# A change to a kernel

A Trainium2 kernel in raw Bass. Each change is traced through the code before it is run; then its result is given, and at the end why.

## The inputs

From the reference program:

~~~python
kernel_name = 'mk_dlrm_tower_d1_rec_r8_4ed4d6'
~~~

The reference program's inputs, by name, type and shape:

~~~text
r_dense_features: float32 [2048, 128]
ids: int32 [2048, 26]
tbl_0: float32 [12500, 128]
tbl_1: float32 [1000, 128]
tbl_2: float32 [1250, 128]
tbl_3: float32 [1000, 128]
tbl_4: float32 [1000, 128]
tbl_5: float32 [1000, 128]
tbl_6: float32 [1000, 128]
tbl_7: float32 [12500, 128]
tbl_8: float32 [12500, 128]
tbl_9: float32 [125000, 128]
tbl_10: float32 [1000, 128]
tbl_11: float32 [1250, 128]
tbl_12: float32 [1000, 128]
tbl_13: float32 [12500, 128]
tbl_14: float32 [1000, 128]
tbl_15: float32 [1250, 128]
tbl_16: float32 [1000, 128]
tbl_17: float32 [1000, 128]
tbl_18: float32 [12500, 128]
tbl_19: float32 [12500, 128]
tbl_20: float32 [1000, 128]
tbl_21: float32 [12500, 128]
tbl_22: float32 [12500, 128]
tbl_23: float32 [1000, 128]
tbl_24: float32 [1250, 128]
tbl_25: float32 [1000, 128]
W_top1: float32 [607, 512]
b_top1: float32 [512]
W_top2: float32 [512, 256]
b_top2: float32 [256]
W_top3: float32 [256, 1]
~~~

## The kernel

This version passes the check below. Lines that stand in the diff are not repeated here, as marked.

~~~python
from contextlib import ExitStack
from itertools import accumulate
import concourse.bass as bass
from concourse import mybir
# ... lines 5 to 11 stand in the diff
COLUMNS = GATHERED + ONE_HOT
CH = 256
NCH = B // CH
TILES = CH // 128
GROUPS = CH // 4
FW = F + 1
KT = 8
KP = ROWS // KT
SPLIT = KP // 16 * 16
# ... lines 21 to 37 stand in the diff
TR_SLOTS = TILES * TR_HALF
PAIRS = (NO + 1) // 2
# ... lines 40 to 79 stand in the diff
    return i % ROW_RING, landed
def wait(eng, sem, value):
    if value > 0:
        eng.wait_ge(sem, value)
def dlrm_tower(nc, dense_t, ids_gather, ids_one_hot, tables, w1_dense, w1_z, w2, b2, w3, out):
    f32, f32r, i32 = mybir.dt.float32, mybir.dt.float32r, mybir.dt.int32
    ALU, ACT = mybir.AluOpType, mybir.ActivationFunctionType
    ctx = ExitStack()
    with ctx:
        def sb(name, shape, dt=f32):
            return ctx.enter_context(nc.sbuf_tensor(name, shape, dt))
        def banks(name, n):
            return [ctx.enter_context(nc.psum_tensor(f"{name}{i}", [128, 512], f32)) for i in range(n)]
        def sem(name):
            return ctx.enter_context(nc.semaphore(name))
        ident = sb("ident", [128, 128])
        first_row = sb("first_row", [128, 1])
        table_hi = sb("table_hi", [128, NO, KT, D], f32r)
        table_lo = sb("table_lo", [128, NO, KT, D], f32r)
        idx = sb("idx", [128, NCH * TILES * NG], i32)
        rows = sb("rows", [128, ROW_RING, TR_TABLES, D])
        idb = sb("idb", [128, ID_RING, 2, CH], i32)
        one_hot = sb("one_hot", [128, OH_RING, CH], f32r)
# ... lines 103 to 141 stand in the diff
        oh_used = sem("oh_used")
        t_done = sem("t_done")
        et_copied = sem("et_copied")
# ... lines 145 to 153 stand in the diff
        h1_hi_done = sem("h1_hi_done")
        h1_split = sem("h1_split")
        h2_sums = sem("h2_sums")
        h2_done = sem("h2_done")
        y_sums = sem("y_sums")
        y_copied = sem("y_copied")
        y_out = sem("y_out")
        waits_apart = sem("waits_apart")
        block = ctx.enter_context(nc.Block())
        def apart(eng):
            eng.sem_inc(waits_apart, 1)
        def et_tile(tile):
# ... lines 166 to 181 stand in the diff
                c, i = divmod(pair, PAIRS)
                before, half = divmod(pair - ID_RING, PAIRS)
                wait(sp, oh_ready, (before * NO + min(2 * half + 2, NO)) * KT)
                n = min(2, NO - 2 * i)
                src = ids_one_hot[c:c + 1, 2 * i:2 * i + n, :]
                sp.dma_start(idb[:, pair % ID_RING, 0:n, :], src.broadcast_to([128, n, CH]))\
                    .then_inc(idb_in[pair % ID_RING], 16)
            def load_dense(c):
                wait(sp, xt_copied, c - 1)
                wait(sp, x_split, c - 1)
                sp.dma_start(xt[c % 2][:, :], dense_t[:, c * CH:(c + 1) * CH]).then_inc(xt_in[c % 2], 16)
            first = TILES * NG
            sp.dma_start(idx[:, 0:first], ids_gather[:, 0:first]).then_inc(idx_in[0], 16)
            load_ids(0)
            for n, f in enumerate(ONE_HOT):
                if n >= STAGES:
                    sp.wait_ge(table_lo_done, n - STAGES + 1)
                src = tables[f].rearrange("(p k) d -> p k d", k=KT)
                sp.dma_start(table[n][0:SPLIT], src[0:SPLIT]).then_inc(table_in[n], 16)
# ... lines 201 to 226 stand in the diff
            nc.gpsimd.iota(first_row[:, :], [[0, 1]], base=0, channel_multiplier=KT,
                           allow_small_or_imprecise_dtypes=True).then_inc(consts, 1)
            pool.wait_ge(consts, 2)
            nc.gpsimd.affine_select(out=ident[:, :], in_=ident[:, :], compare_op=ALU.not_equal, fill=1.0,
                                    base=0, pattern=[[-1, 128]], channel_multiplier=1).then_inc(consts, 1)
            pool.wait_ge(idx_in[0], 16)
            for i in range(NCH * TR_SLOTS):
                if i == TR_SLOTS:
                    pool.wait_ge(idx_in[1], 16)
                wait(pool, t_done, i - ROW_RING + 1)
                apart(pool)
                tile, j = divmod(i, TR_HALF)
                for n in range(SIZES[j]):
                    k = FIELD_AT[j] + n
                    nc.gpsimd.indirect_dma_start(
# ... lines 242 to 247 stand in the diff
                act.wait_ge(table_in[n], 32)
                nc.scalar.copy(table_hi[0:KP, n], table[n][0:KP]).then_inc(table_hi_done, 1)
            for n in range(STAGES):
                table_hi_part(n)
            for kind, c, n in PLAN:
                if kind == "O" and n == 0:
                    wait(act, g_done, (c - 1) * G_BANKS + G_BANKS // 2)
                    if c == 1:
                        act.wait_ge(table_lo_done, NO)
# ... lines 257 to 269 stand in the diff
                    last.then_inc(et_copied, 1)
                if kind == "O" and c == 0 and n + STAGES < NO:
                    table_hi_part(n + STAGES)
# ... lines 273 to 279 stand in the diff
                    bank = n // 2
# ... lines 281 to 303 stand in the diff
                        nc.scalar.activation(h1_parts[0][:, 2 * half:2 * half + 2, :],
                                             m_ps[half][:, :].rearrange("p (m b) -> p m b", m=2), ACT.Relu)\
                            .then_inc(h1_hi_done, 1)
                if kind == "M":
                    act.wait_ge(h2_sums, c + 1)
                    wait(act, y_out, c * 16)
                    for m in range(2):
                        last = nc.scalar.activation(h2[:, m, :], m_ps[0][:, m * CH:(m + 1) * CH], ACT.Relu,
                                                    bias=b2s[:, m:m + 1])
                    last.then_inc(h2_done, 1)
                if kind == "Y":
                    act.wait_ge(y_sums, c + 1)
                    nc.scalar.copy(y, m_ps[1][0:1, 0:CH]).then_inc(y_copied, 1)
                    act.wait_ge(y_copied, c + 1)
                    act.dma_start(out[:, c * CH:(c + 1) * CH], y).then_inc(y_out, 16)
            act.wait_ge(y_out, NCH * 16)
        @block.vector
        def _(dve):
            for bank in g_ps:
                nc.vector.memset(bank[:, 0:G_GROUPS * F], 0.0).then_inc(g_cleared, 1)
            def split_parts(parts, src, hi_done, count, done):
                hi, lo = parts
                nc.vector.tensor_copy(hi, src).then_inc(hi_done, 1)
                dve.wait_ge(hi_done, count)
                nc.vector.tensor_tensor(lo, src, hi.bitcast(f32), ALU.subtract).then_inc(done, 1)
            def table_lo_part(n):
                dve.wait_ge(table_hi_done, n + 1)
                nc.vector.tensor_tensor(table_lo[0:KP, n], table[n][0:KP], table_hi[0:KP, n].bitcast(f32),
                                        ALU.subtract).then_inc(table_lo_done, 1)
            def build(unit):
                c, n = divmod(unit, NO)
                pair = c * PAIRS + n // 2
                if n % 2 == 0:
                    dve.wait_ge(idb_in[pair % ID_RING], (pair // ID_RING + 1) * 16)
                for k in range(KT):
                    at = unit * KT + k
                    wait(dve, oh_used, at - OH_RING + 1)
                    nc.vector.tensor_scalar(one_hot[0:KP, at % OH_RING, :], idb[0:KP, pair % ID_RING, n % 2, :],
                                            first_row[0:KP, 0:1], float(k), ALU.subtract, ALU.is_equal)\
# ... lines 343 to 384 stand in the diff
                        hi, lo = [t[:, 2 * half:2 * half + 2, :] for t in h1_parts]
                        nc.vector.scalar_tensor_tensor(lo, m_ps[half][:, :].rearrange("p (m b) -> p m b", m=2), 0.0,
                                                       hi.bitcast(f32), ALU.max, ALU.subtract).then_inc(h1_split, 1)
# ... lines 388 to 396 stand in the diff
                        rhs = zt_parts[b][:, k - 1, :] if k else x_parts[b][:, :]
                        last = nc.tensor.matmul(m_ps[m // 2][:, m % 2 * CH:(m % 2 + 1) * CH],
                                                w1_parts[a][:, k, m * 128:(m + 1) * 128], rhs,
                                                start=k == m % 2 == 0 and (a, b) == (0, 0),
                                                stop=k == KZ and m % 2 == 1 and (a, b) == (0, 1))
# ... lines 402 to 418 stand in the diff
                        for part in (table_hi, table_lo):
                            last = nc.tensor.matmul(ps[:, n % 2 * CH:(n % 2 + 1) * CH], part[0:KP, n, k, :],
                                                    one_hot[0:KP, at % OH_RING, :], start=k == 0 and part is table_hi,
                                                    stop=k == KT - 1 and part is table_lo)
                        last.then_inc(oh_used, 1)
                if kind == "G":
                    bank = n // 2
                    if c == 0 and n == 0:
                        pe.wait_ge(g_cleared, 2)
                    if n % (G_STEPS // 2) == 0:
                        slot = (n // (G_STEPS // 2) + 1) * TR_HALF - 1
                        pe.wait_ge(et_copied, max(EMPTIED["T", c, slot], EMPTIED["O", c, (NO - 1) // 2 * 2]) + 1)
                        pe.wait_ge(xt_copied, c + 1)
                    if n % 2 == 0:
                        wait(pe, g_copied, c * G_BANKS + bank - 1)
                    e = et_tile(TILES * c + n // (G_STEPS // 2))
# ... lines 435 to 468 stand in the diff
                    pe.wait_ge(x_split, c + 1)
                    wait(pe, h1_split, 2 * c)
# ... lines 471 to 477 stand in the diff
                        for k in range(4):
                            if m == 0 and k == 0:
                                pe.wait_ge(h1_split, 2 * c + 1)
                            if m == 0 and k == 2:
                                pe.wait_ge(h1_split, 2 * c + 2)
                            for a, b in ((0, 0), (1, 0), (0, 1)):
                                last = nc.tensor.matmul(m_ps[0][:, m * CH:(m + 1) * CH],
                                                        w2_parts[a][:, k, m * 128:(m + 1) * 128],
                                                        h1_parts[b][:, k, :],
                                                        start=k == 0 and (a, b) == (0, 0),
                                                        stop=k == 3 and (a, b) == (0, 1))
                    last.then_inc(h2_sums, 1)
                if kind == "Y":
                    pe.wait_ge(h2_done, c + 1)
                    for k in range(H2 // 128):
                        last = nc.tensor.matmul(m_ps[1][0:1, 0:CH], w3s[:, k:k + 1], h2[:, k, :],
                                                start=k == 0, stop=k == H2 // 128 - 1)
                    last.then_inc(y_sums, 1)
def kernel(**inputs):
    import numpy as np
    import concourse.bacc as bacc
    from concourse.bass_utils import run_bass_kernel_spmd
    nc = bacc.Bacc("TRN2", target_bir_lowering=False, num_devices=1)
    arrays = {}
    def give(name, a):
        a = np.ascontiguousarray(a)
# ... lines 504 to 516 stand in the diff
        give("ids_one_hot", one_hot),
        [give(f"tbl_{f}_in", np.asarray(inputs[f"tbl_{f}"])) for f in range(F)],
        give("w1_dense", np.concatenate([w1[:D], w1[D + F + NPAIR:]])),
        give("w1_z", w1_z),
        give("w2", np.asarray(inputs["W_top2"])),
        give("b2", np.asarray(inputs["b_top2"]).reshape(H2 // 128, 128).T),
        give("w3", np.asarray(inputs["W_top3"]).reshape(H2 // 128, 128).T),
    ]
    out = nc.dram_tensor("out", (1, B), mybir.dt.float32, kind="ExternalOutput").ap()
    dlrm_tower(nc, *args, out)
    r = run_bass_kernel_spmd(nc, [arrays], core_ids=[0])
    return r.results[0]["out"].reshape(B, 1)
~~~

## The check

Each version is built for the chip and then run in the instruction-level simulator with its race detector on. The run must end, and the outputs must be finite and agree with the reference within bounds. A version can fail by a data race, a semaphore race, a deadlock, NaN or inf, wrong values, a read of memory that it has not written, or a refusal by the build. The simulator fills memory that was never written with NaN and refuses most reads of bytes that still belong to an earlier tile. The race detector takes semaphore waits and drains, with what follows from them, as order. Queue order serves between TensorE's matmuls and transposes, except in the row-tile case below; on another engine it does not order a compute instruction's write after an earlier compute instruction's read, whatever the distance. It also counts as data races, when nothing orders them, two engines on one PSUM bank and 32-partition quadrant, reads included; two matmuls from different row tiles of one tiling mode into one bank and quadrant; and two Pool instructions in which different Q7 cores both read or both write the same 16 partitions, the cores being counted from each operand's start partition. A wait on an engine's compute instruction covers its earlier compute instructions. Most reads of SBUF or PSUM bytes last written under another tensor's name are refused, padding included.

## Change 1, to the kernel above

~~~diff
--- before.py
+++ after.py
@@ -5,7 +5,7 @@
 B, F, D = 2048, 26, 128
 H1, H2 = 512, 256
 NPAIR = F * (F - 1) // 2
-ONE_HOT = (1, 3, 4, 5, 6, 10, 12, 14, 16)
+ONE_HOT = (1, 3, 4, 5, 6, 10, 12, 14, 16, 17)
 ROWS = 1000
 GATHERED = tuple(f for f in range(F) if f not in ONE_HOT)
 NO, NG = len(ONE_HOT), len(GATHERED)
@@ -21,17 +21,18 @@
 TILE_W = 128 * FW
 ET_TILES = 3
 PHASE = [(step[0], int(step[1:])) for step in (
-    "T0 G4 G5 O5 T1 G6 G7 X0 O6 T2 A0 A1 O7 T3 A2 A3 O8 Z0 Z1 K0 T4 Z2 K1 "
-    "T5 G0 G1 K2 T6 G2 G3 T7 O0 T8 O1 M0 O2 T9 O3 Y0 O4").split()]
+    "T0 O5 G4 G5 O6 G6 G7 T1 X0 O7 D0 D1 O8 T2 Z0 D2 K0 O9 T3 D3 D4 D5 Z1 K1 G0 G1 T4 D6 O0 G2 G3 D7 O1 T5 D8 "
+    "O2 Z2 T6 K2 O3 T7 O4 M0 Y0").split()]
 AHEAD = 5
+LAST_SP, LAST_ACT, LAST_POOL = (0, 1), (2,), (3,)
 G_STEPS = 8
 def later(kind, n):
     if kind == "O" and n < AHEAD:
         return 1
-    return -1 if kind in "AZXKMY" or kind == "G" and n >= G_STEPS // 2 else 0
-PLAN = [(kind, p + later(kind, n), n) for p in range(-1, NCH + 1) for kind, n in PHASE
+    return -1 if kind in "DZXKMY" or kind == "G" and n >= G_STEPS // 2 else 0
+PLAN = [(kind, p + later(kind, n), n) for p in range(-1, NCH + 2) for kind, n in PHASE
         if 0 <= p + later(kind, n) < NCH]
-SIZES = (4, 4, 3, 3, 3)
+SIZES = (4, 4, 4, 4)
 FIELD_AT = list(accumulate(SIZES, initial=0))
 TR_TABLES = max(SIZES)
 TR_HALF = len(SIZES)
@@ -40,40 +41,36 @@
 G_BANKS = 4
 G_GROUPS = GROUPS // G_BANKS
 ID_RING = 2
-OH_RING = 16
+OH_RING = 12
 ROW_RING = 6
-STAGES = 4
+STAGES = 5
 def ends_pair(n):
     return n % 2 == 1 or n == NO - 1
 STARTED = [x for x in PLAN if x[0] == "T" or x[0] == "O" and x[2] % 2 == 0]
 SLOT = {x: i for i, x in enumerate(STARTED)}
 EMPTIED = {(kind, c, n - n % 2 if kind == "O" else n): i for i, (kind, c, n) in enumerate(
     x for x in PLAN if x[0] == "T" or x[0] == "O" and ends_pair(x[2]))}
-A_BANKS = -(-F // 8)
-PACKS = [(i // 8, (i, i + 2), i // 4 * 4 + 1 + i % 2) for i in range(F - 2) if i % 4 < 2] + \
-    [(A_BANKS - 1, (i,), i + 1) for i in (F - 2, F - 1)]
-PACK_AT = list(accumulate([len(cols) * (FW - f) for _, cols, f in PACKS], initial=0))
-KZ = -(-PACK_AT[-1] // 128)
+BLOCKS = ((6, 4, 0, 0), (14, 4, 0, 80), (10, 4, 1, 0), (0, 2, 1, 64), (22, 2, 1, 116), (24, 2, 1, 124),
+          (2, 2, 2, 0), (4, 2, 2, 48), (18, 4, 2, 92))
+KZ = 3
 ZW = KZ * 128
-A_USES = A_BANKS + KZ
-W_LOADS = 16 * (KZ + 5)
-W_READY = 3 + 2 * (1 + KZ)
+W_READY = 1 + 2 * (KZ + 2)
+BIAS_ROW = ZW - 1
+QUARTERS = 4
+ET_BANKS = 4
+LANDED = [16 * QUARTERS * sum(block[2] == part for block in BLOCKS) for part in range(KZ)]
 def z_inputs():
-    rows = []
-    for _, cols, f in PACKS:
-        for i in cols:
-            for j in range(f, FW):
+    rows = [-1] * ZW
+    for i0, n, part, at in BLOCKS:
+        for j in range(i0 + 1, FW):
+            for i in range(i0, i0 + n):
+                r = part * 128 + at + (j - i0 - 1) * n + i - i0
                 if j == F:
-                    rows.append(D + COLUMNS[i])
+                    rows[r] = D + COLUMNS[i]
                 elif j > i:
                     a, b = sorted((COLUMNS[i], COLUMNS[j]))
-                    rows.append(D + F + a * (F - 1) - a * (a - 1) // 2 + b - a - 1)
-                else:
-                    rows.append(-1)
-    return rows + [-1] * (ZW - len(rows))
-def a_use(c, i):
-    use = c * A_USES + i
-    return use % 2, use // 2 + 1
+                    rows[r] = D + F + a * (F - 1) - a * (a - 1) // 2 + b - a - 1
+    return rows
 def rows_use(c, n):
     i = c * TR_SLOTS + n
     landed = sum(16 * SIZES[j % TR_HALF] for j in range(i % ROW_RING, i + 1, ROW_RING))
@@ -103,39 +100,41 @@
         xt = [sb(f"xt{i}", [128, CH]) for i in range(2)]
         et = sb("et", [128, ET_TILES * TILE_W])
         gram = sb("gram", [128, GROUPS * F])
-        spare = et[:, (ET_TILES - 1) * TILE_W:]
-        staging = [spare[:, n * KT * D:(n + 1) * KT * D] for n in range(STAGES - 1)] + [gram[:, 0:KT * D]]
-        table = [staging[n % STAGES].rearrange("p (k d) -> p k d", k=KT) for n in range(NO)]
-        raw = [n for n in range(NO) if n % STAGES < STAGES - 1]
-        w2_raw = staging[raw[-2] % STAGES]
-        w1_late = staging[raw[-1] % STAGES]
-        w1_again = w1_late[:, 0:H1]
-        z = sb("z", [128, 4, ZW])
+        zt_raw = sb("zt_raw", [128, KZ, CH])
         x_parts = [sb(f"x_{part}", [128, CH], f32r) for part in ("hi", "lo")]
         zt_parts = [sb(f"zt_{part}", [128, KZ, CH], f32r) for part in ("hi", "lo")]
         h1_parts = [sb(f"h1_{part}", [128, H1 // 128, CH], f32r) for part in ("hi", "lo")]
         h2 = sb("h2", [128, H2 // 128, CH])
         y = h2[0:1, 0, :]
+        spare = et[:, (ET_TILES - 1) * TILE_W:]
+        raw = sb("raw", [128, 1024])
+        W = KT * D
+        staging = [spare[:, 0:W], spare[:, W:2 * W], spare[:, 2 * W:3 * W], gram[:, 0:W]] + \
+            [raw[:, i * W:(i + 1) * W] for i in range(STAGES - 4)]
+        table = [staging[n % STAGES].rearrange("p (k d) -> p k d", k=KT) for n in range(NO)]
+        flat_h2, flat_z = [t[:, :, :].rearrange("p a b -> p (a b)") for t in (h2, zt_raw)]
+        w1_raw = [flat_h2, flat_z[:, 0:H1], raw[:, 0:H1], spare[:, W:W + H1]]
+        w1_again = raw[:, H1:2 * H1]
+        w2_raw = spare[:, 0:W]
         w1_parts = [sb(f"w1_{part}", [128, 1 + KZ, H1], f32r) for part in ("hi", "lo")]
-        flat_z = z[:, :, :].rearrange("p a b -> p (a b)")
-        w1_raw = [flat_z[:, i * H1:(i + 1) * H1] for i in range(KZ)] + [w1_late[:, H1:2 * H1]]
         w2_parts = [sb(f"w2_{part}", [128, H1 // 128, H2], f32r) for part in ("hi", "lo")]
         w3s = sb("w3s", [128, H2 // 128])
         b2s = sb("b2s", [128, H2 // 128])
-        et_ps = banks("et_ps", 2)
+        et_ps = banks("et_ps", ET_BANKS)
         g_ps = banks("g_ps", 2)
-        a_ps = banks("a_ps", 2)
         m_ps = banks("m_ps", 2)
         idx_in = [sem(f"idx_in{i}") for i in range(2)]
         idb_in = [sem(f"idb_in{i}") for i in range(ID_RING)]
         table_in = [sem(f"table_in{n}") for n in range(NO)]
         xt_in = [sem(f"xt_in{i}") for i in range(2)]
-        w_in = sem("w_in")
+        w_in = [sem(f"w_in{i}") for i in range(KZ + 3)]
         consts = sem("consts")
         table_hi_done = sem("table_hi_done")
         table_lo_done = sem("table_lo_done")
         w_ready = sem("w_ready")
-        z_cleared = sem("z_cleared")
+        one_set = sem("one_set")
+        z_in = [sem(f"z_in{n}") for n in range(KZ)]
+        z_in_late = [sem(f"z_in_late{n}") for n in range(KZ)]
         g_cleared = sem("g_cleared")
         rows_in = [sem(f"rows_in{j}") for j in range(ROW_RING)]
         oh_ready = sem("oh_ready")
@@ -145,9 +144,8 @@
         xt_copied = sem("xt_copied")
         g_done = sem("g_done")
         g_copied = sem("g_copied")
-        a_done = sem("a_done")
-        a_free = [sem(f"a_free{i}") for i in range(2)]
         zt_hi_done = sem("zt_hi_done")
+        zt_split = sem("zt_split")
         x_hi_done = sem("x_hi_done")
         x_split = sem("x_split")
         h1_sums = sem("h1_sums")
@@ -166,16 +164,16 @@
             return et[:, tile % ET_TILES * TILE_W:(tile % ET_TILES + 1) * TILE_W]
         def et_fields(tile, f, n):
             return et_tile(tile).rearrange("d (b f) -> d f b", f=FW)[:, f:f + n, :]
-        def z_pieces(n, a_bank):
-            for at, (bank, cols, f) in zip(PACK_AT, PACKS):
-                if bank == n:
-                    half = cols[0] % 2 * GROUPS
-                    i = cols[0] % 8 // 2
-                    dst = z[0:GROUPS, :, at:at + len(cols) * (FW - f)]
-                    src = a_bank[half:half + GROUPS, :].rearrange("g (i q f) -> g i q f", i=4, q=4)
-                    yield dst.rearrange("g q (i f) -> g i q f", i=len(cols)), src[:, i:i + len(cols), :, f:FW]
-        def by_act(c, n):
-            return c == NCH - 1 and n % 2 == 1
+        def move_block(eng, c, n, quarters, landed=z_in):
+            i0, width, part, at = BLOCKS[n]
+            for q in quarters:
+                src = gram[32 * q + i0 + 1:32 * q + FW, i0 * GROUPS:(i0 + width) * GROUPS]
+                dst = zt_raw[at:at + width * (F - i0), part, q * GROUPS:(q + 1) * GROUPS]
+                eng.dma_start(dst, src.rearrange("j (i g) -> j i g", i=width)).then_inc(landed[part], 16)
+        def await_gram(eng, c):
+            eng.wait_ge(g_copied, (c + 1) * G_BANKS)
+            eng.wait_ge(one_set, 1)
+            wait(eng, zt_split, c * KZ)
         @block.sync
         def _(sp):
             def load_ids(pair):
@@ -201,26 +199,33 @@
                 sp.dma_start(table[n][SPLIT:KP], src[SPLIT:KP]).then_inc(table_in[n], 16)
                 if n == 1:
                     load_ids(1)
-                if n == 2:
+                if n == 4:
                     load_dense(0)
-                if n >= STAGES and n % 2 == 1:
-                    load_ids(n // 2)
+                if n in (5, 7, NO - 1):
+                    load_ids({5: 2, 7: 3}.get(n, PAIRS - 1))
+            loaded = PAIRS
             sp.dma_start(idx[:, first:], ids_gather[:, first:]).then_inc(idx_in[1], 16)
             load_dense(1)
+            sp.wait_ge(table_lo_done, 9)
+            sp.dma_start(w1_raw[0], w1_dense[0:D, :]).then_inc(w_in[0], 16)
+            sp.dma_start(w1_again, w1_dense[D:, :]).then_inc(w_in[0], 16)
             for k in range(KZ):
-                src = w1_z[(k - 1) * 128:k * 128, :] if k else w1_dense[0:D, :]
-                sp.dma_start(w1_raw[k], src).then_inc(w_in, 16)
-            sp.dma_start(b2s[:, :], b2).then_inc(w_in, 16)
-            sp.dma_start(w3s[:, :], w3).then_inc(w_in, 16)
-            sp.wait_ge(table_lo_done, NO)
+                sp.dma_start(w1_raw[1 + k], w1_z[k * 128:(k + 1) * 128, :]).then_inc(w_in[1 + k], 16)
             sp.dma_start(w2_raw.rearrange("p (k n) -> p k n", n=H2), w2.rearrange("(k p) n -> p k n", p=128))\
-                .then_inc(w_in, 16)
-            sp.dma_start(w1_again, w1_dense[D:, :]).then_inc(w_in, 16)
-            sp.dma_start(w1_raw[KZ], w1_z[(KZ - 1) * 128:, :]).then_inc(w_in, 16)
-            for pair in range(NO // 2, NCH * PAIRS):
-                load_ids(pair)
-                if pair % PAIRS == 0 and pair // PAIRS >= 2:
-                    load_dense(pair // PAIRS)
+                .then_inc(w_in[KZ + 1], 16)
+            sp.dma_start(b2s[:, :], b2).then_inc(w_in[KZ + 2], 16)
+            sp.dma_start(w3s[:, :], w3).then_inc(w_in[KZ + 2], 16)
+            for kind, c, n in PLAN:
+                if kind == "O" and ends_pair(n):
+                    pair = c * PAIRS + n // 2 + ID_RING
+                    if loaded <= pair < NCH * PAIRS:
+                        load_ids(pair)
+                        if pair % PAIRS == 0 and pair // PAIRS >= 2:
+                            load_dense(pair // PAIRS)
+                if kind == "D":
+                    if n == 0:
+                        await_gram(sp, c)
+                    move_block(sp, c, n, range(QUARTERS) if c < NCH - 1 else LAST_SP)
         @block.gpsimd
         def _(pool):
             nc.gpsimd.memset(ident[:, :], 0.0).then_inc(consts, 1)
@@ -242,6 +247,10 @@
                         out=rows[:, i % ROW_RING, n, :], out_offset=None, in_=tables[GATHERED[k]],
                         in_offset=bass.IndirectOffsetOnAxis(idx[:, tile * NG + k:tile * NG + k + 1], 0))\
                         .then_inc(rows_in[i % ROW_RING], 16)
+            if LAST_POOL:
+                await_gram(pool, NCH - 1)
+                for n in range(len(BLOCKS)):
+                    move_block(pool, NCH - 1, n, LAST_POOL, z_in_late)
         @block.scalar
         def _(act):
             def table_hi_part(n):
@@ -257,13 +266,13 @@
                         act.wait_ge(w_ready, W_READY)
                     act.wait_ge(xt_in[c % 2], (c // 2 + 1) * 16)
                     for t in range(TILES):
-                        last = nc.scalar.copy(et_fields(TILES * c + t, F, 1)[:, 0, :],
-                                              xt[c % 2][:, t * 128:(t + 1) * 128])
+                        last = nc.scalar.copy(et_fields(TILES * c + t, F, 1)[:, 0, :].rearrange("d (q g) -> d q g", q=4),
+                                              xt[c % 2][:, :].rearrange("d (q t g) -> d t q g", q=4, t=TILES)[:, t])
                     last.then_inc(xt_copied, 1)
                 if kind == "O" and ends_pair(n):
                     act.wait_ge(oh_used, (c * NO + n + 1) * KT)
                     held = n % 2 + 1
-                    src = et_ps[SLOT["O", c, n - n % 2] % 2][:, 0:held * CH]\
+                    src = et_ps[SLOT["O", c, n - n % 2] % ET_BANKS][:, 0:held * CH]\
                         .rearrange("d (f t b) -> d t f b", f=held, t=TILES)
                     for t in range(TILES):
                         last = nc.scalar.copy(et_fields(TILES * c + t, NG + n - n % 2, held), src[:, t])
@@ -273,7 +282,7 @@
                 if kind == "T":
                     act.wait_ge(t_done, c * TR_SLOTS + n + 1)
                     tile, j = divmod(c * TR_SLOTS + n, TR_HALF)
-                    src = et_ps[SLOT["T", c, n] % 2][:, 0:SIZES[j] * 128]
+                    src = et_ps[SLOT["T", c, n] % ET_BANKS][:, 0:SIZES[j] * 128]
                     nc.scalar.copy(et_fields(tile, FIELD_AT[j], SIZES[j]),
                                    src.rearrange("d (f b) -> d f b", f=SIZES[j])).then_inc(et_copied, 1)
                 if kind == "G" and n % 2 == 1:
@@ -281,23 +290,31 @@
                     act.wait_ge(g_done, c * G_BANKS + bank + 1)
                     if c == 0 and n == 1:
                         act.wait_ge(table_lo_done, NO)
+                    if c > 0 and n == 1:
+                        for part in range(KZ):
+                            act.wait_ge(z_in[part], c * LANDED[part])
                     dst = gram[:, :].rearrange("p (f g) -> p g f", f=F)[:, bank * G_GROUPS:(bank + 1) * G_GROUPS, :]
                     src = g_ps[bank % 2][:, 0:G_GROUPS * F].rearrange("p (g f) -> p g f", f=F)
                     nc.scalar.copy(dst, src).then_inc(g_copied, 1)
-                if kind == "A" and by_act(c, n):
-                    bank, use = a_use(c, n)
-                    act.wait_ge(a_done, c * A_USES + n + 1)
-                    for dst, src in z_pieces(n, a_ps[bank]):
-                        last = nc.scalar.copy(dst, src)
-                    last.then_inc(a_free[bank], 1)
+                if kind == "D" and c == NCH - 1 and LAST_ACT:
+                    if n == 0:
+                        await_gram(act, c)
+                    move_block(act, c, n, LAST_ACT)
                 if kind == "Z":
-                    act.wait_ge(a_done, c * A_USES + A_BANKS + n + 1)
-                    src = a_ps[a_use(c, A_BANKS + n)[0]][:, 0:CH].rearrange("z (q g) -> z q g", q=4)
-                    nc.scalar.copy(zt_parts[0][:, n, :].rearrange("z (g q) -> z q g", q=4), src)\
-                        .then_inc(zt_hi_done, 1)
+                    if c == NCH - 1 and LAST_POOL:
+                        late = LANDED[n] * len(LAST_POOL) // QUARTERS
+                        act.wait_ge(z_in_late[n], late)
+                        act.wait_ge(z_in[n], (c + 1) * LANDED[n] - late)
+                    else:
+                        act.wait_ge(z_in[n], (c + 1) * LANDED[n])
+                    if c == 0:
+                        act.wait_ge(w_ready, W_READY)
+                    wait(act, h1_sums, 2 * c)
+                    nc.scalar.copy(zt_parts[0][:, n, :], zt_raw[:, n, :]).then_inc(zt_hi_done, 1)
                 if kind == "K" and n == KZ - 1:
                     if c == 0:
-                        act.wait_ge(w_in, W_LOADS)
+                        act.wait_ge(w_ready, W_READY)
+                        act.wait_ge(w_in[KZ + 2], 32)
                     wait(act, h2_sums, c)
                     for half in range(2):
                         act.wait_ge(h1_sums, 2 * c + half + 1)
@@ -343,42 +360,36 @@
                         .then_inc(oh_ready, 1)
                 if unit + 1 < NO:
                     table_lo_part(unit + 1)
-            def split_weights():
-                dve.wait_ge(w_in, W_LOADS)
-                split_parts([t[:, :, :] for t in w2_parts], w2_raw.rearrange("p (k n) -> p k n", n=H2),
-                            w_ready, 1, w_ready)
-                nc.vector.tensor_tensor(w1_raw[0], w1_raw[0], w1_again, ALU.add).then_inc(w_ready, 1)
-                dve.wait_ge(w_ready, 3)
-                for k in range(1 + KZ):
-                    split_parts([t[:, k, :] for t in w1_parts], w1_raw[k], w_ready, 2 * k + 4, w_ready)
-                dve.wait_ge(w_ready, W_READY)
-                nc.vector.memset(z[0:GROUPS, :, PACK_AT[-1]:ZW], 0.0).then_inc(z_cleared, 1)
-                dve.wait_ge(z_cleared, 1)
-                nc.vector.memset(z[0:GROUPS, :, PACK_AT[-1]:PACK_AT[-1] + 1], 1.0).then_inc(z_cleared, 1)
+            def split_weights(k):
+                if k == 0:
+                    dve.wait_ge(w_in[0], 32)
+                    nc.vector.tensor_tensor(w1_raw[0], w1_raw[0], w1_again, ALU.add).then_inc(w_ready, 1)
+                    dve.wait_ge(w_ready, 1)
+                else:
+                    dve.wait_ge(w_in[k], 16)
+                if k <= KZ:
+                    split_parts([t[:, k, :] for t in w1_parts], w1_raw[k], w_ready, 2 * k + 2, w_ready)
+                else:
+                    split_parts([t[:, :, :] for t in w2_parts], w2_raw.rearrange("p (k n) -> p k n", n=H2),
+                                w_ready, 2 * k + 2, w_ready)
+            nc.vector.memset(zt_raw[96:128, KZ - 1, :], 1.0).then_inc(one_set, 1)
             dve.wait_ge(consts, 3)
             table_lo_part(0)
             build(0)
             for kind, c, n in PLAN:
                 if kind == "O" and c * NO + n + 1 < NCH * NO:
                     build(c * NO + n + 1)
-                if kind == "G" and c == 0 and n == G_STEPS // 2 - 1:
-                    split_weights()
-                if kind == "G" and n == G_STEPS // 2:
+                if kind == "G" and c == 0 and n < 4:
+                    for k in ((0, 1), (2,), (3,), (4,))[n]:
+                        split_weights(k)
+                if kind == "G" and n == 7:
                     wait(dve, h1_sums, 2 * c)
                     dve.wait_ge(xt_in[c % 2], (c // 2 + 1) * 16)
                     split_parts([t[:, :] for t in x_parts], xt[c % 2][:, :], x_hi_done, c + 1, x_split)
-                if kind == "A" and not by_act(c, n):
-                    bank, use = a_use(c, n)
-                    dve.wait_ge(a_done, c * A_USES + n + 1)
-                    for dst, src in z_pieces(n, a_ps[bank]):
-                        last = nc.vector.tensor_copy(dst, src)
-                    last.then_inc(a_free[bank], 1)
                 if kind == "Z":
-                    bank, use = a_use(c, A_BANKS + n)
                     dve.wait_ge(zt_hi_done, c * KZ + n + 1)
-                    hi, lo = [t[:, n, :].rearrange("z (g q) -> z q g", q=4) for t in zt_parts]
-                    nc.vector.tensor_tensor(lo, a_ps[bank][:, 0:CH].rearrange("z (q g) -> z q g", q=4),
-                                            hi.bitcast(f32), ALU.subtract).then_inc(a_free[bank], 1)
+                    nc.vector.tensor_tensor(zt_parts[1][:, n, :], zt_raw[:, n, :], zt_parts[0][:, n, :].bitcast(f32),
+                                            ALU.subtract).then_inc(zt_split, 1)
                 if kind == "K" and n == KZ - 1:
                     for half in range(2):
                         dve.wait_ge(h1_hi_done, 2 * c + half + 1)
@@ -388,9 +399,6 @@
         @block.tensor
         def _(pe):
             pe.wait_ge(consts, 3)
-            def wait_a(c, i):
-                bank, use = a_use(c, i)
-                pe.wait_ge(a_free[bank], use)
             def first_layer(c, k):
                 for m in range(4):
                     for a, b in ((0, 0), (1, 0), (0, 1)):
@@ -402,17 +410,17 @@
                     if k == KZ and m % 2 == 1:
                         last.then_inc(h1_sums, 1)
             for kind, c, n in PLAN:
-                if (kind == "T" or kind == "O" and n % 2 == 0) and SLOT[kind, c, n] >= 2:
-                    pe.wait_ge(et_copied, EMPTIED[STARTED[SLOT[kind, c, n] - 2]] + 1)
+                if (kind == "T" or kind == "O" and n % 2 == 0) and SLOT[kind, c, n] >= ET_BANKS:
+                    pe.wait_ge(et_copied, EMPTIED[STARTED[SLOT[kind, c, n] - ET_BANKS]] + 1)
                 if kind == "T":
                     place, landed = rows_use(c, n)
-                    ps = et_ps[SLOT["T", c, n] % 2]
+                    ps = et_ps[SLOT["T", c, n] % ET_BANKS]
                     pe.wait_ge(rows_in[place], landed)
                     for k in range(SIZES[n % TR_HALF]):
                         last = nc.tensor.transpose(ps[:, k * 128:(k + 1) * 128], rows[:, place, k, :], ident[:, :])
                     last.then_inc(t_done, 1)
                 if kind == "O":
-                    ps = et_ps[SLOT["O", c, n - n % 2] % 2]
+                    ps = et_ps[SLOT["O", c, n - n % 2] % ET_BANKS]
                     for k in range(KT):
                         at = (c * NO + n) * KT + k
                         pe.wait_ge(oh_ready, at + 1)
@@ -435,34 +443,11 @@
                     for i in range(GROUPS // G_STEPS):
                         grp = n * GROUPS // G_STEPS + i
                         for q in range(4):
-                            at, col = (4 * grp + q) % 128 * FW, grp % G_GROUPS * F
+                            at, col = (32 * q + grp % 32) * FW, grp % G_GROUPS * F
                             last = nc.tensor.matmul(g_ps[bank % 2][32 * q:32 * q + FW, col:col + F], e[:, at:at + FW],
                                                     e[:, at:at + F], start=True, stop=True)
                     if n % 2 == 1:
                         last.then_inc(g_done, 1)
-                if kind == "A":
-                    if n == 0:
-                        pe.wait_ge(g_copied, (c + 1) * G_BANKS)
-                    if c * A_USES + n >= 2:
-                        wait_a(c, n - 2)
-                    a_bank = a_ps[a_use(c, n)[0]]
-                    apart(pe)
-                    for i in range(8 * n, min(8 * n + 8, F), 2):
-                        last = nc.tensor.transpose(a_bank[:, i % 8 * 64:i % 8 * 64 + 128],
-                                                   gram[:, i * GROUPS:(i + 2) * GROUPS], ident[:, :])
-                    last.then_inc(a_done, 1)
-                if kind == "Z":
-                    pe.wait_ge(z_cleared, 2)
-                    if n == 0:
-                        wait_a(c, A_BANKS - 1)
-                    wait_a(c, A_BANKS + n - 2)
-                    apart(pe)
-                    a_bank = a_ps[a_use(c, A_BANKS + n)[0]]
-                    for q in range(4):
-                        last = nc.tensor.transpose(a_bank[:, q * GROUPS:(q + 1) * GROUPS],
-                                                   z[0:GROUPS, q, n * 128:(n + 1) * 128],
-                                                   ident[0:GROUPS, 0:GROUPS])
-                    last.then_inc(a_done, 1)
                 if kind == "X":
                     if c == 0:
                         pe.wait_ge(w_ready, W_READY)
@@ -471,7 +456,7 @@
                     wait(pe, y_copied, c)
                     first_layer(c, 0)
                 if kind == "K":
-                    wait_a(c, A_BANKS + n)
+                    pe.wait_ge(zt_split, c * KZ + n + 1)
                     first_layer(c, n + 1)
                 if kind == "M":
                     for m in range(2):
@@ -504,13 +489,14 @@
         arrays[name] = a
         return nc.dram_tensor(name, a.shape, mybir.dt.from_np(a.dtype), kind="ExternalInput").ap()
     ids = np.asarray(inputs["ids"])
-    gather = ids[:, list(GATHERED)].reshape(NCH * TILES, 128, NG).transpose(1, 0, 2).reshape(128, NCH * TILES * NG)
-    one_hot = ids[:, list(ONE_HOT)].reshape(NCH, CH, NO).transpose(0, 2, 1)
+    gather = ids[:, list(GATHERED)].reshape(NCH, QUARTERS, TILES, 32, NG).transpose(1, 3, 0, 2, 4)\
+        .reshape(128, NCH * TILES * NG)
+    one_hot = ids[:, list(ONE_HOT)].reshape(NCH, QUARTERS, TILES, 32, NO).transpose(0, 4, 2, 1, 3).reshape(NCH, NO, CH)
     w1 = np.asarray(inputs["W_top1"])
     z_rows = np.array(z_inputs())
     w1_z = np.zeros((ZW, H1), w1.dtype)
     w1_z[z_rows >= 0] = w1[z_rows[z_rows >= 0]]
-    w1_z[PACK_AT[-1]] = np.asarray(inputs["b_top1"])
+    w1_z[BIAS_ROW] = np.asarray(inputs["b_top1"])
     args = [
         give("dense_t", np.asarray(inputs["r_dense_features"]).T),
         give("ids_gather", gather),
~~~

### Trace

1. Hunks in order.
 - Constants: `ONE_HOT` gains field 17, so NO=10, NG=16, PAIRS=5. `PHASE`, `later`, `PLAN` and `SIZES` change. `OH_RING` goes 16 to 12, `STAGES` 4 to 5. `BLOCKS` replaces the packs.
 - Buffers: `z` and `a_ps` go; `zt_raw` and `raw` come; `staging`, `w1_raw`, `w1_again`, `w2_raw` move. `et_ps` has 4 banks.
 - Semaphores: `w_in` becomes a list; `one_set`, `z_in`, `z_in_late`, `zt_split` are new; `z_cleared`, `a_done`, `a_free` go.
 - `move_block` and `await_gram` replace the transposes of gram.
 - sync: weight loads and block moves are re-ordered. gpsimd: late moves.
 - scalar: D and Z branches, new et and xt layouts.
 - vector: `split_weights(k)` is spread over G0 to G3.
 - tensor: A and Z go, K waits `zt_split`.
 - host: ids are permuted and the bias row moved.

2. PSUM: 4 `et_ps` + 2 `g_ps` + 2 `m_ps` = 8 banks, exactly the banks there are.
 SBUF in bytes per partition: ident 512, first_row 4, two tables 81920, idx 1024, rows 12288, idb 4096, one_hot 12288, xt 2048, et 41472, gram 6656, zt_raw 3072, x_parts 2048, zt_parts 6144, h1_parts 8192, h2 2048, raw 4096, w1_parts 16384, w2_parts 8192, w3s and b2s 16. Total 212500. The Trainium skill (SBUF) gives 224 KiB less 16 KiB of descriptor scratch, 212992. It fits by a few hundred bytes, and alignment of a few small tensors stays below that.

3. Plan order. T has c=p; O0 to O4 have c=p+1; O5 to O9 and G0 to G3 have c=p; G4 to G7, D, Z, X, K, M, Y have c=p-1. Trip p=-1 gives O0..O4 of chunk 0. Trip p=0 gives T0, O5, O6, T1, O7, O8, T2, O9, T3, G0, G1, T4, O0 of chunk 1, G2, G3 and so on. The end of `PLAN`, `range(-1, NCH + 2)`, is filtered by the chunk test.

4. Could the scalar queue deadlock at O0 of chunk 1, where it waits `w_ready` for `W_READY` = 1+2*5 = 11? DVE reaches splits 3 and 4 at G2 and G3, after `build(11)`. That build needs at most `oh_used` 95-12+1=84. PE runs O0 of chunk 1 in slot 10, which waits for slot 6 (the pair O8/O9), emptied earlier by the scalar engine; it then raises `oh_used` to 88. DVE proceeds, so no cycle is formed there.

5. Coverage of `zt_raw`. Part 0: (6,4) takes 20*4=80 rows at 0, (14,4) takes 12*4=48 at 80, ending at 128. Part 1: 64, then 52 to 116, then 8 to 124, then 4 to 128. Part 2: 48, 44 to 92, 32 to 124. Rows 124 to 127 of part 2 hold the ones from `memset(zt_raw[96:128, KZ - 1, :], 1.0)`, with row 127 being `BIAS_ROW` 383. Every row is written under this name before Z reads it. `one_set` orders the overlap on rows 96 to 123.

6. First use of `zt_raw` as weight staging: `flat_z[:, 0:H1]` is parts 0 and 1, apart from the ones in part 2. D of chunk 0 waits `g_copied` 4, which the scalar engine reaches only after its `W_READY` wait, so the weight split is finished before blocks land.

7. Staging slots of the one-hot tables, `table[n]` on `staging[n % 5]`:
 - n=5, 6, 7 go to the three pieces of `spare`;
 - n=8 goes to `gram`;
 - n=9 goes to `staging[4]`, which is `raw[:, 0:1024]`.
 The load of table 9 waits `table_lo_done` 9-5+1=5, so the earlier occupant, table 4, is finished. That part is ordered.

8. Next user of `raw`: `w1_again = raw[:, H1:2 * H1]` covers columns 512 to 1023, and `w1_raw[2]` is `raw[:, 0:H1]`. Both lie wholly over table 9. Their gate on the sync queue is `sp.wait_ge(table_lo_done, 9)`.
 Question: does 9 include the subtraction for table 9? The increments come from `table_lo_part(0)` and then `table_lo_part(unit + 1)` at the end of each build. Part n brings the count to n+1. Count 9 is therefore part 8, made after `build(7)`. Table 9 is the tenth, made after `build(8)`, with count 10. The removed code waited for NO before its loads into the late staging; the new number 9 is one less than the new NO.

9. Can another wait close it? Between that line and the loads nothing waits.
 - Earlier on sync, `load_ids(4)` waits `oh_ready` for min(6,10)*8=48, which is only six units.
 - `load_dense(1)` has `xt_copied` and `x_split` at 0, so no wait is emitted.
 - `w_in[0]` is waited only by readers.
 - The sync queue never waits `table_in[9]`, nor `table_hi_done`.
 DVE's `table_lo_part(9)` waits `table_hi_done` 10, which orders it after the scalar copy and after the table load, but not against the weight DMA.

10. The timeline. DVE finishes part 8 and raises the count to 9. Sync issues `w1_raw[0]`, then `w1_again` into `raw`, then the z weights, among them `raw[:, 0:512]`. Meanwhile DVE runs `build(8)`, eight `tensor_scalar` instructions gated by `oh_used`, and only then reads `table[9][0:KP]`, which is `raw`. The DMA write and this read have no order in either direction. Part 9 may read weights instead of embeddings. The scalar `table_hi_part(9)`, emitted at O4 of chunk 0, is no better tied to the weight DMA by the sync wait. The table load itself is on the same queue, and the Trainium skill (DMA) says that two DMAs on one queue are not ordered in their writes; only a completion semaphore orders them.

11. Other uses of staging after count 9: `w2_raw` is table 5's slot and `w1_raw[3]` is table 6's, both finished by then. `w1_raw[0]` is `h2`, unused until M. Only `raw` is exposed.

12. Forecast: the missing order on `raw` is met early, in start-up, on every schedule that the detector examines, since order is judged by waits. Wrong embeddings for field 17 would come with it, but the unordered access is reported first. A data race is expected, on the weight DMA into `raw` against the reads (or load) of table 9.

Verdict before the run: it fails with a data race (chance of passing: 4 in 100).

### Result

The version failed with a data race.

~~~text
RaceCondition: Single-core race (core 0)
WRITE(raw) without proper synchronization with prior op READ(raw) which is DVE instruction #85, but this WRITE is only synchronized with DVE instructions through #76. The current op is SDMA packets on HWDGE queue of SP (qSPDynamicHW) engines 0,1,2,3,4,5,6,7,8,9,10,11,12,13,14,15 (#30 on engine 0).
Prior Instruction I-2134 : DVE TensorTensor wait:S[table_hi_done]>=10 out=[dt.float32r@table_lo_set+9216:[[10240, 125], [1, 1024]]] in=[dt.float32@raw_set:[[1024, 125], [1, 1024]], dt.float32@table_hi_set+9216:[[10240, 125], [1, 1024]]] op=AluOpType.subtract  update:S[table_lo_done]++1
Current Instruction I-91 :  SP DMACopy out=[dt.float32@raw_set+512:[[1024, 128], [1, 512]]] in=[dt.float32@w1_dense_set+65536:[[512, 128], [1, 512]]] queue=qSPDynamicHW mode=Copy oob_is_err=True cce_op=AluOpType.bypass single_packet=False ant_dge_precooked=True  update:S[w_in0]+=16
~~~

## Why change 1 failed

Another version passed the same check. Against the failing version:

~~~diff
--- before.py
+++ after.py
@@ -109,8 +109,8 @@
         spare = et[:, (ET_TILES - 1) * TILE_W:]
         raw = sb("raw", [128, 1024])
         W = KT * D
-        staging = [spare[:, 0:W], spare[:, W:2 * W], spare[:, 2 * W:3 * W], gram[:, 0:W]] + \
-            [raw[:, i * W:(i + 1) * W] for i in range(STAGES - 4)]
+        staging = [spare[:, i * W:(i + 1) * W] for i in range(3)] + \
+            [raw[:, i * W:(i + 1) * W] for i in range(STAGES - 4)] + [gram[:, 0:W]]
         table = [staging[n % STAGES].rearrange("p (k d) -> p k d", k=KT) for n in range(NO)]
         flat_h2, flat_z = [t[:, :, :].rearrange("p a b -> p (a b)") for t in (h2, zt_raw)]
         w1_raw = [flat_h2, flat_z[:, 0:H1], raw[:, 0:H1], spare[:, W:W + H1]]
~~~

Table 9 goes to `staging[n % STAGES]`, so `staging[4]`, which is `raw[:, 0:1024]`. The weight loads `w1_again = raw[:, H1:2 * H1]` and `raw[:, 0:H1]` reuse those bytes, but sync issues them after only `sp.wait_ge(table_lo_done, 9)`.

Part n raises that count to n+1, so 9 covers tables 0 to 8. Table 9 is subtracted by I-2134 after `build(8)`. The message matches: the read is DVE #85, the wait reaches #76, and the nine from #77 to #85 are eight `tensor_scalar` instructions and the subtraction. The `table_lo_set+9216` offset is 9*1024, and I-91 writes `raw_set+512`, the `w1_again` half.

The repaired `staging` list puts `raw` at index 3 and `gram` at index 4. Table 8 now uses `raw`, which count 9 covers, and table 9 uses `gram`, which the scalar engine overwrites only after `act.wait_ge(table_lo_done, NO)`. This orders the accesses, so it cures the fault.

The deciding rule is the code's count, with the checker's demand for an order between write and earlier read. The Trainium skill's big-picture page calls unsynchronised access to the same memory a real hazard. A chip could subtract from weights instead of field 17's embeddings, giving wrong sums (not run).

The trace in hindsight. Step 8 decided it: count 9 is part 8, and table 9's part is the tenth. Steps 9 and 10 found no other wait and put `build(8)` before the read, as the gap from #76 to #85 confirms. The message names only the DVE read against the `w1_again` load; the scalar copy of table 9 and the table load itself, which steps 9 and 10 also doubt, remain likely and not run. They go with the same move of `raw`. The passing version leaves step 2's space total and step 4's deadlock question unharmed in the simulator.

To carry over. When a change re-assigns staging slots that later loads reuse, work out which table last occupies each slot and check that the count waited for includes that table's last read.
